# A change to a kernel

A Trainium2 kernel in raw Bass. Each change is traced through the code before it is run; then its result is given, and at the end why.

## The inputs

The reference program's inputs, by name, type and shape:

~~~text
L0_attn_x: float32 [4, 1024, 128]
L0_attn_Wq: float32 [128, 128]
L0_attn_bq: float32 [128]
L0_attn_Wk: float32 [128, 128]
L0_attn_bk: float32 [128]
L0_attn_Wv: float32 [128, 128]
L0_attn_bv: float32 [128]
L0_attn_Wo: float32 [128, 128]
L0_attn_bo: float32 [128]
L0_ffn_weight: float32 [128, 128]
L0_ffn_bias: float32 [128]
L0_ffn_delta_w: float32 [128, 4]
L0_ffn_delta_act: float32 [1]
~~~

## The kernel

This version passes the check below. Parts that the changes do not touch are left out, as marked.

~~~python
import math
from contextlib import ExitStack
import concourse.bass as bass
from concourse import mybir
F32 = mybir.dt.float32
BF16 = mybir.dt.bfloat16
I32 = mybir.dt.int32
ALU = mybir.AluOpType
ACT = mybir.ActivationFunctionType
AX = mybir.AxisListType
B, L, D = 4, 1024, 128
HEADS, HD = 16, 8
SLOTS = 4
HPS = HEADS // SLOTS
HALF = L // 2
KT = L // 128
HALVES = 2 * SLOTS
TOTAL_HALVES = B * HALVES
PAIRS = 16
TERMS = [(0, 0), (0, 1), (0, 2), (1, 0), (1, 1), (2, 0)]
PROD_ROWS = HD * len(TERMS)
BIAS_ROWS = 3
SHIFT_ROWS = 2
MAX_K = PROD_ROWS + BIAS_ROWS
EXP_K = MAX_K + SHIFT_ROWS
ODD = 64
VW = 32
BLK = 32
NBLK = D // BLK
FP4_MAX = 6.0
TINY = 1e-30
EPS = 1e-5
EXPONENT = 0x7F800000
ROUND = 1.5 * 2.0 ** 23 * 0.5
QSCALE = 1.0 / math.sqrt(HD)
V_TAIL = ["sums_inverted", "attended", "residual1", "stats1", "moments1", "normed1", "amax", "amax_kept", "power", "scale",
          "inverse", "factor", "clipped", "exponents", "rounder", "residual2", "stats2", "moments2", "normed2"]
G_TAIL = ["x_biased", "var1", "rstd1", "z", "normed1_biased", "rounded_up", "rounded", "quantised", "var2", "rstd2"]
def v_tail(tb, step):
    return tb * len(V_TAIL) + V_TAIL.index(step) + 1
def g_tail(tb, step):
    return tb * len(G_TAIL) + G_TAIL.index(step) + 1
def max_slot(k):
    return (2 * k + (k >= 8)) % 3
def exp_slot(k):
    return (2 * k + 1 + (k >= 8)) % 3
OTHER_SLOT = 16 % 3
def layer(nc, x, Wq, bq, Wk, bk, Wv, bv, Wo, bo, Wf, bf_, dw, da, key_rows, one_rows, ident_f, ident_b, out):
    q_rows = nc.dram_tensor("query_rows", (B, PROD_ROWS, HEADS, L), BF16, kind="Internal").ap()
    k_rows = nc.dram_tensor("key_rows_scratch", (B, PROD_ROWS, HEADS, L), BF16, kind="Internal").ap()
    shift_dram = nc.dram_tensor("shift_scratch", (TOTAL_HALVES, 32, 128), BF16, kind="Internal").ap()
    heads_dram = nc.dram_tensor("head_outputs", (B, SLOTS, 128, L), F32, kind="Internal").ap()
    ctx = ExitStack()
    with ctx:
        def sb(name, shape, dt=F32):
            return ctx.enter_context(nc.sbuf_tensor(name, shape, dt))
        def sem(name):
            return ctx.enter_context(nc.semaphore(name))
        q_stack = sb("q_stack", [128, SLOTS, HPS, L], BF16)
        k_stack = sb("k_stack", [128, SLOTS, HPS, HALF], BF16)
        v_stage = sb("v_stage", [128, SLOTS, KT, HPS, VW])
        probs = sb("probs", [128, PAIRS, 2, HALF])
        neg_max = sb("neg_max", [128, 2, 16])
        shift_parts = sb("shift_parts", [128, 32], BF16)
        shift_turned = sb("shift_turned", [128, 32], BF16)
        heads_sb = sb("heads_sb", [128, 2, HALF])
        x_in = sb("x_in", [128, KT, D])
        xT = sb("xT", [128, L])
        q_full = sb("q_full", [128, L])
        k_full = sb("k_full", [128, L])
        rest = sb("rest", [128, L])
# ... lines 72 to 74 left out
        numer = sb("numer", [128, L])
        denom = sb("denom", [128, L])
        x_res = sb("x_res", [128, KT, D])
        res = sb("res", [128, KT, D])
        stats = sb("stats", [128, KT, 6])
        moments = sb("moments", [128, KT, 2])
        var_eps = sb("var_eps", [128, KT])
        rstd = sb("rstd", [128, KT])
        normed = sb("normed", [128, KT, D])
        normed_b = sb("normed_b", [128, KT, D])
        amax = sb("amax", [128, KT * NBLK])
        power = sb("power", [128, KT * NBLK])
        scale = sb("scale", [128, KT * NBLK])
        inv = sb("inv", [128, KT * NBLK])
        z = sb("z", [128, KT, D])
        rounder = denom[:, :].rearrange("p (t d) -> p t d", t=KT)
        xq = sb("xq", [128, KT, D], BF16)
        xqT = sb("xqT", [128, L], BF16)
        w_in = res[:, 0:4, :]
        wT = sb("wT", [128, 4, D])
        wf, wf_z, wf_g, wfT = (normed[:, n, :] for n in range(4))
        wf_small = sb("wf_small", [128, 5, NBLK])
        wf_parts = sb("wf_parts", [128, 3, D], BF16)
        idf = sb("idf", [128, 128])
        idb = sb("idb", [128, 128], BF16)
        bias_cols = sb("bias_cols", [128, 3])
        bias_all = sb("bias_all", [128, 3, D])
# ... lines 102 to 107 left out
        psum = ctx.enter_context(nc.psum_tensor("psum", [128, 8, 512], F32))
        head_sum = psum[:, 6:8, :]
        def ring(s):
            return psum[:, 2 * s:2 * s + 2, :]
        w_loaded = sem("w_loaded")
        consts_loaded = sem("consts_loaded")
        x_loaded = sem("x_loaded")
        stack_loaded = [sem(f"stack_loaded{i}") for i in range(SLOTS)]
        stack_consts = sem("stack_consts")
        q_saved, k_saved = sem("q_saved"), sem("k_saved")
        shift_saved = sem("shift_saved")
        shift_loaded = [sem(f"shift_loaded{i}") for i in range(2)]
# ... lines 120 to 123 left out
        max_ready, max_taken = sem("max_ready"), sem("max_taken")
        scores_ready, probs_ready = sem("scores_ready"), sem("probs_ready")
# ... lines 126 to 128 left out
        xT_ready, xT_copied = sem("xT_ready"), sem("xT_copied")
        q_ready, q_copied, k_ready, k_copied = sem("q_ready"), sem("q_copied"), sem("k_ready"), sem("k_copied")
        v_ready, v_copied = sem("v_ready"), sem("v_copied")
        parts_v, parts_g = sem("parts_v"), sem("parts_g")
        tail_v, tail_g = sem("tail_v"), sem("tail_g")
        o_ready, xqT_ready, xqT_copied, f_ready = sem("o_ready"), sem("xqT_ready"), sem("xqT_copied"), sem("f_ready")
        prep_v, prep_w, prep_wf, prep_act = sem("prep_v"), sem("prep_w"), sem("prep_wf"), sem("prep_act")
        ones_set = sem("ones_set")
        W_LOADS, CONST_LOADS = 16 * 5, 16 * 9
        def has_max(h):
            return h + 2 < TOTAL_HALVES
        block = ctx.enter_context(nc.Block())
        @block.sync
        def _(sp):
            def load_x(nb):
                if not (isinstance(nb, int) and nb == 0):
                    sp.wait_ge(xT_ready, nb)
                sp.dma_start(x_in[:, :, :], x[nb, :, :].rearrange("(t p) d -> p t d", p=128)).then_inc(x_loaded, 16)
            def save_parts(nb, rows, parts, done, count):
                sp.wait_ge(parts_g, nb * 4 + count)
                for t, term in enumerate(TERMS):
                    part = term[0] if rows is q_rows else term[1]
                    sp.dma_start(rows[nb, HD * t:HD * (t + 1), :, :].rearrange("d h t -> h d t"),
                                 parts[:, part, :]).then_inc(done, 16)
            def load_stack(nb, slot):
                if not (isinstance(nb, int) and nb == 0):
                    sp.wait_ge(scores_ready, (nb - 1) * HALVES * PAIRS + (2 * slot + 2) * PAIRS)
                sp.wait_ge(q_saved, (nb + 1) * 16 * len(TERMS))
                sp.wait_ge(k_saved, (nb + 1) * 16 * len(TERMS))
                hs = slice(HPS * slot, HPS * (slot + 1))
                for n, row in enumerate((0, ODD)):
                    sp.dma_start(q_stack[row:row + PROD_ROWS, slot, :, :], q_rows[nb, :, hs, :])\
                      .then_inc(stack_loaded[slot], 16)
                    sp.dma_start(k_stack[row:row + PROD_ROWS, slot, :, :],
                                 k_rows[nb, :, hs, n * HALF:(n + 1) * HALF]).then_inc(stack_loaded[slot], 16)
            def place_shift(b, h):
                H = b * HALVES + h
                slot, qh = h // 2, h % 2
                sp.wait_ge(shift_trn, H + 1)
                sp.dma_start(shift_dram[H, :, :].rearrange("c (g r) -> g c r", g=4), shift_turned[:, :])\
                  .then_inc(shift_saved, 16)
                sp.wait_ge(shift_saved, 16 * (H + 1))
                src = shift_dram[H, :, :].rearrange("(s h t) q -> s h (t q)", s=2, h=HPS)
                for row in (MAX_K, ODD + MAX_K):
                    sp.dma_start(q_stack[row:row + SHIFT_ROWS, slot, :, qh * HALF:(qh + 1) * HALF], src)\
                      .then_inc(shift_loaded[h % 2], 16)
            def save_heads(b, h):
                sp.wait_ge(heads_copied, b * HALVES + h + 1)
                sp.dma_start(heads_dram[b, h // 2, :, (h % 2) * HALF:(h % 2 + 1) * HALF], heads_sb[:, h % 2, :])\
                  .then_inc(heads_saved[h % 2], 16)
            def load_residual(tb):
                if not (isinstance(tb, int) and tb == 0):
                    sp.wait_ge(max_taken, (tb + 1) * HALVES * PAIRS)
                sp.dma_start(x_res[:, :, :], x[tb, :, :].rearrange("(t p) d -> p t d", p=128))\
                  .then_inc(x_res_loaded, 16)
            def load_heads(tb):
                for p in range(2):
                    sp.wait_ge(heads_saved[p], 16 * SLOTS * (tb + 1))
                if not (isinstance(tb, int) and tb == 0):
                    sp.wait_ge(scores_ready, (tb + 1) * HALVES * PAIRS)
                rows = heads_dram[tb, :, :, :].rearrange("s (h r) t -> (s h) r t", r=VW)
                sp.dma_start(denom[:, :], rows[:, HD:2 * HD, :]).then_inc(heads_loaded, 16)
                sp.dma_start(numer[:, :], rows[:, 0:HD, :]).then_inc(heads_loaded, 16)
            def store_out(tb):
                sp.wait_ge(tail_v, v_tail(tb, "normed2"))
                sp.dma_start(out[tb, :, :].rearrange("(t p) d -> p t d", p=128), res[:, :, :])\
                  .then_inc(res_free, 16)
            load_x(0)
            sp.dma_start(idf[:, :], ident_f).then_inc(w_loaded, 16)
            for n, w in enumerate((Wq, Wk, Wv, Wo)):
                sp.dma_start(w_in[:, n, :], w).then_inc(w_loaded, 16)
            sp.dma_start(bias_cols[:, 0:1], bq.rearrange("(p o) -> p o", o=1)).then_inc(consts_loaded, 16)
            sp.dma_start(bias_cols[:, 1:2], bk.rearrange("(p o) -> p o", o=1)).then_inc(consts_loaded, 16)
            sp.dma_start(wf, Wf).then_inc(consts_loaded, 16)
            sp.dma_start(deltas[:, 0:NBLK], dw).then_inc(consts_loaded, 16)
            sp.dma_start(deltas[:, NBLK:NBLK + 1], da.partition_broadcast(128)).then_inc(consts_loaded, 16)
            for n, v in enumerate((bv, bo, bf_)):
                sp.dma_start(bias_all[:, n, :], v.partition_broadcast(128)).then_inc(consts_loaded, 16)
            sp.dma_start(idb[:, :], ident_b).then_inc(consts_loaded, 16)
            for n, row in enumerate((0, ODD)):
                sp.dma_start(q_stack[row + PROD_ROWS:row + MAX_K, :, :, :], one_rows).then_inc(stack_consts, 16)
                sp.dma_start(k_stack[row + PROD_ROWS:row + EXP_K, :, :, :],
                             key_rows[:, :, :, n * HALF:(n + 1) * HALF].rearrange("r s h t -> r (s h) t"))\
                  .then_inc(stack_consts, 16)
            save_parts(0, q_rows, q_parts, q_saved, 2)
            save_parts(0, k_rows, k_parts, k_saved, 4)
            for slot in range(SLOTS):
                load_stack(0, slot)
            place_shift(0, 0)
            def batch_row(b, first, last):
# ... lines 219 to 250 left out
            load_residual(B - 1)
            load_heads(B - 1)
            store_out(B - 1)
            sp.wait_ge(res_free, 16 * (B + 1))
        @block.tensor
        def _(pe):
            def scores_unit(dst, stat, mov, rows):
                for n, row in enumerate((0, ODD)):
                    mm = nc.tensor.matmul(dst[:, n, :], stat(row, row + rows), mov(row, row + rows),
                                          start=True, stop=True)
                return mm
            def max_unit(h, k, s):
                slot, head, qt = h // 2, k // 4, k % 4
                q0 = (h % 2) * HALF + qt * 128
                scores_unit(ring(s), lambda a, z: q_stack[a:z, slot, head, q0:q0 + 128],
                            lambda a, z: k_stack[a:z, slot, head, :], MAX_K).then_inc(max_ready, 1)
            def exp_unit(h, k, s):
                slot, qh, tp, head = h // 2, h % 2, k // 4, k % 4
                scores_unit(ring(s), lambda a, z: k_stack[a:z, slot, head, tp * 128:(tp + 1) * 128],
                            lambda a, z: q_stack[a:z, slot, head, qh * HALF:(qh + 1) * HALF], EXP_K)\
                    .then_inc(scores_ready, 1)
            def weigh_values(b, h, kt):
                H = b * HALVES + h
                slot = h // 2
                pe.wait_ge(probs_ready, H * PAIRS + 4 * (kt // 2) + 4)
                if kt == 0:
                    if h % 2 == 0:
                        pe.wait_ge(v_staged, b * SLOTS + slot + 1)
                    if not (isinstance(H, int) and H < 2):
                        pe.wait_ge(heads_copied, H - 1)
                for head in range(HPS):
                    mm = nc.tensor.matmul(head_sum[32 * head:32 * head + VW, h % 2, :],
                                          v_stage[:, slot, kt, head, :],
                                          probs[:, 4 * (kt // 2) + head, kt % 2, :],
                                          start=(kt == 0), stop=(kt == KT - 1))
                mm.then_inc(pv_done, 1)
            def turn_x(nb, s):
                pe.wait_ge(x_loaded, 16 * (nb + 1))
                for t in range(KT):
                    mm = nc.tensor.transpose(ring(s)[:, t // 4, (t % 4) * 128:(t % 4 + 1) * 128],
                                             x_in[:, t, :], idf[:, :])
                mm.then_inc(xT_ready, 1)
            def project(nb, s, w, ready):
                pe.wait_ge(xT_copied, nb + 1)
                for n in range(2):
                    mm = nc.tensor.matmul(ring(s)[:, n, :], wT[:, w, :], xT[:, n * 512:(n + 1) * 512],
                                          start=True, stop=True)
                mm.then_inc(ready, 1)
            def project_values(nb, s):
                pe.wait_ge(xT_copied, nb + 1)
                for t in range(KT):
                    mm = nc.tensor.matmul(ring(s)[:, t // 4, (t % 4) * 128:(t % 4 + 1) * 128],
                                          xT[:, t * 128:(t + 1) * 128], wT[:, 2, :], start=True, stop=True)
                mm.then_inc(v_ready, 1)
            def project_out(tb, s):
                pe.wait_ge(tail_v, v_tail(tb, "attended"))
                for t in range(KT):
                    mm = nc.tensor.matmul(ring(s)[:, t // 4, (t % 4) * 128:(t % 4 + 1) * 128],
                                          numer[:, t * 128:(t + 1) * 128], wT[:, 3, :], start=True, stop=True)
                mm.then_inc(o_ready, 1)
            def turn_quantised(tb, s):
                pe.wait_ge(tail_g, g_tail(tb, "quantised"))
                dst = ring(s)[:, 0, :].bitcast(BF16)
                for t in range(KT):
                    mm = nc.tensor.transpose(dst[:, t * 128:(t + 1) * 128], xq[:, t, :], idb[:, :])
                mm.then_inc(xqT_ready, 1)
            def linear(tb, s):
                pe.wait_ge(xqT_copied, tb + 1)
                for t in range(KT):
                    for n in range(3):
                        mm = nc.tensor.matmul(ring(s)[:, t // 4, (t % 4) * 128:(t % 4 + 1) * 128],
                                              xqT[:, t * 128:(t + 1) * 128], wf_parts[:, n, :],
                                              start=(n == 0), stop=(n == 2))
                mm.then_inc(f_ready, 1)
            pe.wait_ge(w_loaded, W_LOADS)
            turn_x(0, 0)
            for n in range(4):
                mm = nc.tensor.transpose(psum[:, 6, n * 128:(n + 1) * 128], w_in[:, n, :], idf[:, :])
            mm.then_inc(prep_w, 1)
            pe.wait_ge(prep_v, 1)
            project(0, 1, 0, q_ready)
            project(0, 2, 1, k_ready)
            project_values(0, 0)
            pe.wait_ge(prep_wf, 1)
            nc.tensor.transpose(psum[:, 7, 0:128], wf_z, idf[:, :]).then_inc(prep_w, 1)
            pe.wait_ge(stack_consts, 16 * 4)
            pe.wait_ge(stack_loaded[0], 16 * 4)
            for m in range(2 * PAIRS):
                if m == 0:
                    pe.wait_ge(v_copied, 1)
                elif m == 1:
                    pe.wait_ge(q_copied, 1)
                elif m == 2:
                    pe.wait_ge(k_copied, 1)
                else:
                    pe.wait_ge(max_taken, m - 2)
                max_unit(m // PAIRS, m % PAIRS, m % 3)
            def batch_row(b, first, last):
                nb, tb = b + 1, b - 1
                for h in range(HALVES):
                    H = b * HALVES + h
                    with_max = not last or h + 2 < HALVES
                    mb, mh = (b, h + 2) if h + 2 < HALVES else (nb, h + 2 - HALVES)
                    other = [not last, not last, not last, not first, not last, False, not first, not first][h]
                    for k in range(PAIRS):
                        g = H * PAIRS + k
                        if with_max:
                            if k == 0 and mh % 2 == 0:
                                pe.wait_ge(stack_loaded[mh // 2], (mb + 1) * 16 * 4)
                            if first and h == 0 and k < 2:
                                pe.wait_ge(max_taken, 2 * PAIRS - 1)
                            elif k == 8:
                                pe.wait_ge(max_taken, g + 2 * PAIRS)
                            else:
                                pe.wait_ge(probs_ready, g - 1)
                            if k == 9 and other:
                                wait_other(b, h)
                            max_unit(mh, k, max_slot(k))
                        if k == 0:
                            pe.wait_ge(shift_loaded[h % 2], 32 * ((b * HALVES + h) // 2 + 1)
                                       if isinstance(b, int) else 32 * (b * SLOTS + h // 2 + 1))
                        if k == 8:
                            pe.wait_ge(probs_ready, g)
                        elif with_max:
                            pe.wait_ge(max_taken, g + 2 * PAIRS)
                        else:
                            if k == 0:
                                pe.wait_ge(max_taken, TOTAL_HALVES * PAIRS)
                            pe.wait_ge(probs_ready, g - 2)
                            if k == 10 and other:
# ... lines 381 to 406 left out
            def wait_other(b, h):
                nb, tb = b + 1, b - 1
                if h == 0:
                    pe.wait_ge(xT_copied, nb + 1)
                if h == 1:
                    pe.wait_ge(q_copied, nb + 1)
                if h == 2:
                    pe.wait_ge(k_copied, nb + 1)
                if h == 3:
                    pe.wait_ge(tail_v, v_tail(tb, "residual1"))
                if h == 4:
                    pe.wait_ge(v_copied, nb + 1)
                if h == 6:
                    pe.wait_ge(xqT_copied, tb + 1)
                if h == 7:
                    pe.wait_ge(tail_v, v_tail(tb, "residual2"))
# ... lines 423 to 426 left out
            for kt in (KT - 2, KT - 1):
                weigh_values(B - 1, HALVES - 1, kt)
            pe.wait_ge(probs_ready, TOTAL_HALVES * PAIRS)
            project_out(B - 1, 0)
            turn_quantised(B - 1, 1)
            linear(B - 1, 2)
        @block.scalar
        def _(act):
            def flat(t):
                return t.rearrange("p a b -> p (a b)")
            def copy_xT(nb, s):
                act.wait_ge(xT_ready, nb + 1)
                if not (isinstance(nb, int) and nb == 0):
                    act.wait_ge(v_ready, nb)
                nc.scalar.activation(xT[:, :], flat(ring(s)), ACT.Identity).then_inc(xT_copied, 1)
            def copy_q(nb, s):
                act.wait_ge(q_ready, nb + 1)
                if not (isinstance(nb, int) and nb == 0):
                    act.wait_ge(parts_g, 4 * nb)
                nc.scalar.activation(q_full[:, :], flat(ring(s)), ACT.Identity,
                                     bias=bias_cols[:, 2:3], scale=QSCALE).then_inc(q_copied, 1)
            def copy_k(nb, s):
                act.wait_ge(k_ready, nb + 1)
                if not (isinstance(nb, int) and nb == 0):
                    act.wait_ge(parts_g, 4 * nb)
                nc.scalar.activation(k_full[:, :].rearrange("p (e t r) -> p e t r", e=2, r=128),
                                     flat(ring(s)).rearrange("p (t e r) -> p e t r", e=2, r=128),
                                     ACT.Identity, bias=bias_cols[:, 1:2]).then_inc(k_copied, 1)
            def copy_v(nb, s):
                act.wait_ge(v_ready, nb + 1)
                if not (isinstance(nb, int) and nb == 0):
                    act.wait_ge(v_staged, nb * SLOTS)
                nc.scalar.activation(flat(v_full[:, :, :]), flat(ring(s)), ACT.Identity).then_inc(v_copied, 1)
            def copy_xqT(tb, s):
                act.wait_ge(xqT_ready, tb + 1)
                nc.scalar.activation(xqT[:, :], ring(s)[:, 0, :].bitcast(BF16), ACT.Identity).then_inc(xqT_copied, 1)
            def copy_heads(b, h):
                H = b * HALVES + h
                act.wait_ge(pv_done, (H + 1) * KT)
                if not (isinstance(H, int) and H < 2):
                    act.wait_ge(heads_saved[h % 2], 16 * (b * SLOTS + h // 2))
                nc.scalar.activation(heads_sb[:, h % 2, :], head_sum[:, h % 2, :], ACT.Identity)\
                    .then_inc(heads_copied, 1)
            act.wait_ge(consts_loaded, CONST_LOADS)
            nc.scalar.activation(tanhs[:, :], deltas[:, :], ACT.Tanh, scale=4.0).then_inc(prep_act, 1)
            act.wait_ge(prep_act, 1)
            nc.scalar.activation(tweak[:, :], tanhs[:, :], ACT.Exp, scale=0.5 * math.log(2.0)).then_inc(prep_act, 1)
            nc.scalar.activation(bias_cols[:, 2:3], bias_cols[:, 0:1], ACT.Identity, scale=QSCALE)\
                .then_inc(prep_act, 1)
# ... lines 476 to 480 left out
            def batch_row(b, first, last):
                nb, tb = b + 1, b - 1
                for h in range(HALVES):
                    H = b * HALVES + h
                    for k in range(PAIRS):
                        act.wait_ge(scores_ready, H * PAIRS + k + 1)
                        if not (first and h == 0):
                            act.wait_ge(pv_done, (H - 1) * KT + 2 * (k // 4) + 2)
# ... lines 489 to 510 left out
            copy_xqT(B - 1, 1)
        @block.vector
        def _(dve):
            def flat(t):
                return t.rearrange("p a b -> p (a b)")
            def blocks(t):
                return t[:, :, :].rearrange("p t (n e) -> p (t n) e", e=BLK)
            def take_max(mb, mh, k, s):
                Hm = mb * HALVES + mh
                dve.wait_ge(max_ready, Hm * PAIRS + k + 1)
                if k == 0 and not (isinstance(Hm, int) and Hm < 2):
                    dve.wait_ge(shift_lo, Hm - 1)
                nc.vector.tensor_reduce(neg_max[:, mh % 2, k:k + 1], flat(ring(s)), op=ALU.max, axis=AX.X,
                                        negate=True).then_inc(max_taken, 1)
            def shift_high(b, h):
                H = b * HALVES + h
                dve.wait_ge(max_taken, (H + 1) * PAIRS)
                if not (isinstance(H, int) and H == 0):
                    dve.wait_ge(shift_trn, H)
                nc.vector.tensor_copy(shift_parts[:, 0:16], neg_max[:, h % 2, :]).then_inc(shift_hi, 1)
            def shift_turn(b, h):
                H = b * HALVES + h
                dve.wait_ge(shift_lo, H + 1)
                if not (isinstance(H, int) and H == 0):
                    dve.wait_ge(shift_saved, 16 * H)
                nc.vector.transpose(shift_turned[:, :], shift_parts[:, :]).then_inc(shift_trn, 1)
            def q_hi(nb):
                dve.wait_ge(q_copied, nb + 1)
                if not (isinstance(nb, int) and nb == 0):
                    dve.wait_ge(q_saved, nb * 16 * len(TERMS))
                nc.vector.tensor_copy(q_parts[:, 0, :], q_full[:, :]).then_inc(parts_v, 1)
            def q_mid(nb):
                dve.wait_ge(parts_g, 4 * nb + 1)
                nc.vector.tensor_copy(q_parts[:, 1, :], rest[:, :]).then_inc(parts_v, 1)
            def k_hi(nb):
                dve.wait_ge(k_copied, nb + 1)
                if not (isinstance(nb, int) and nb == 0):
                    dve.wait_ge(k_saved, nb * 16 * len(TERMS))
                nc.vector.tensor_copy(k_parts[:, 0, :], k_full[:, :]).then_inc(parts_v, 1)
            def k_mid(nb):
                dve.wait_ge(parts_g, 4 * nb + 3)
                nc.vector.tensor_copy(k_parts[:, 1, :], rest[:, :]).then_inc(parts_v, 1)
            def invert_sums(tb):
                dve.wait_ge(heads_loaded, 32 * (tb + 1))
                nc.vector.reciprocal(denom[:, :], denom[:, :]).then_inc(tail_v, 1)
            def attended(tb):
                dve.wait_ge(tail_v, v_tail(tb, "sums_inverted"))
                nc.vector.tensor_tensor(numer[:, :], numer[:, :], denom[:, :], ALU.mult).then_inc(tail_v, 1)
            def residual1(tb, s):
                dve.wait_ge(o_ready, tb + 1)
                dve.wait_ge(tail_g, g_tail(tb, "x_biased"))
                dve.wait_ge(res_free, 16 * (tb + 1))
                nc.vector.tensor_tensor(flat(res[:, :, :]), flat(ring(s)), flat(x_res[:, :, :]), ALU.add)\
                    .then_inc(tail_v, 1)
            def row_stats(tb, after, done):
                dve.wait_ge(tail_v, v_tail(tb, after))
                for t in range(KT):
                    last = nc.vector.bn_stats(stats[:, t, :], res[:, t, :])
                last.then_inc(tail_v, 1)
            def wait_stats(tb, which):
                dve.wait_ge(tail_v, v_tail(tb, which))
            def row_moments():
                for t in range(KT):
                    last = nc.vector.bn_aggr(moments[:, t, :], stats[:, t, :])
                last.then_inc(tail_v, 1)
            def normalise(tb, g_step, dst):
                dve.wait_ge(tail_g, g_tail(tb, g_step))
                for t in range(KT):
                    last = nc.vector.tensor_scalar(dst[:, t, :], res[:, t, :], moments[:, t, 0:1], rstd[:, t:t + 1],
                                                   ALU.subtract, ALU.mult)
                last.then_inc(tail_v, 1)
            def block_amax(tb):
                dve.wait_ge(tail_v, v_tail(tb, "normed1"))
                nc.vector.tensor_reduce(amax[:, :], blocks(normed), op=ALU.max, axis=AX.X,
                                        apply_absolute_value=True).then_inc(tail_v, 1)
            def amax_kept(tb):
                dve.wait_ge(tail_v, v_tail(tb, "amax"))
                nc.vector.tensor_scalar(amax[:, :], amax[:, :], TINY, None, ALU.max).then_inc(tail_v, 1)
            def block_power(tb):
                dve.wait_ge(tail_v, v_tail(tb, "amax_kept"))
                nc.vector.tensor_scalar(power[:, :].bitcast(I32), amax[:, :].bitcast(I32), EXPONENT, None,
                                        ALU.bitwise_and).then_inc(tail_v, 1)
            def block_scale(tb):
                dve.wait_ge(tail_v, v_tail(tb, "power"))
                nc.vector.tensor_scalar(scale[:, :], power[:, :], 0.25, None, ALU.mult).then_inc(tail_v, 1)
            def block_inverse(tb):
                dve.wait_ge(tail_v, v_tail(tb, "scale"))
                nc.vector.reciprocal(inv[:, :], scale[:, :]).then_inc(tail_v, 1)
            def block_factor(tb):
                dve.wait_ge(tail_v, v_tail(tb, "inverse"))
                nc.vector.tensor_scalar(inv[:, :], inv[:, :], inv_tweak[:, 0:1], None, ALU.mult).then_inc(tail_v, 1)
            def clip(tb):
                dve.wait_ge(tail_g, g_tail(tb, "z"))
                nc.vector.tensor_scalar(flat(z[:, :, :]), flat(z[:, :, :]), FP4_MAX, -FP4_MAX, ALU.min, ALU.max)\
                    .then_inc(tail_v, 1)
            def exponents(tb):
                dve.wait_ge(tail_v, v_tail(tb, "clipped"))
                nc.vector.tensor_scalar(flat(rounder[:, :, :]).bitcast(I32), flat(z[:, :, :]).bitcast(I32),
                                        EXPONENT, None, ALU.bitwise_and).then_inc(tail_v, 1)
            def make_rounder(tb):
                dve.wait_ge(tail_v, v_tail(tb, "exponents"))
                nc.vector.tensor_scalar(flat(rounder[:, :, :]), flat(rounder[:, :, :]), 1.0, ROUND, ALU.max, ALU.mult)\
                    .then_inc(tail_v, 1)
            def residual2(tb, s):
                dve.wait_ge(f_ready, tb + 1)
                dve.wait_ge(tail_g, g_tail(tb, "normed1_biased"))
                nc.vector.scalar_tensor_tensor(out=flat(res[:, :, :]), in0=flat(ring(s)),
                                               scalar=tweak[:, NBLK:NBLK + 1], in1=flat(normed_b[:, :, :]),
                                               op0=ALU.mult, op1=ALU.add).then_inc(tail_v, 1)
            done = [0]
            def chain(ins):
                done[0] += 1
                ins.then_inc(prep_v, 1)
                dve.wait_ge(prep_v, done[0])
            dve.wait_ge(prep_w, 1)
            chain(nc.vector.tensor_copy(flat(wT[:, :, :]), psum[:, 6, :]))
            nc.vector.memset(eps_t[:, :], EPS).then_inc(res_free, 16)
            nc.vector.memset(minus_half[:, :], -0.5)
            nc.vector.memset(v_stage[:, :, :, :, :].rearrange("p s t h c -> p (s t h) c")[:, :, HD:VW], 1.0)\
                .then_inc(ones_set, 1)
            q_hi(0)
            q_mid(0)
# ... lines 633 to 757 left out
            normalise(tb, "rstd2", res)
        @block.gpsimd
        def _(pool):
            def flat(t):
                return t.rearrange("p a b -> p (a b)")
            def blocks(t):
                return t[:, :, :].rearrange("p t (n e) -> p (t n) e", e=BLK)
            each = [128, KT * NBLK, BLK]
            def shift_low(b, h):
                H = b * HALVES + h
                pool.wait_ge(shift_hi, H + 1)
                nc.gpsimd.tensor_tensor(shift_parts[:, 16:32], neg_max[:, h % 2, :], shift_parts[:, 0:16],
                                        ALU.subtract).then_inc(shift_lo, 1)
            def q_rest(nb):
                pool.wait_ge(parts_v, 4 * nb + 1)
                if not (isinstance(nb, int) and nb == 0):
                    pool.wait_ge(parts_g, 4 * nb)
                nc.gpsimd.tensor_tensor(rest[:, :], q_full[:, :], q_parts[:, 0, :], ALU.subtract).then_inc(parts_g, 1)
            def q_lo(nb):
                pool.wait_ge(parts_v, 4 * nb + 2)
                nc.gpsimd.tensor_tensor(q_parts[:, 2, :], rest[:, :], q_parts[:, 1, :], ALU.subtract)\
                    .then_inc(parts_g, 1)
            def k_rest(nb):
                pool.wait_ge(parts_v, 4 * nb + 3)
                pool.wait_ge(parts_g, 4 * nb + 2)
                nc.gpsimd.tensor_tensor(rest[:, :], k_full[:, :], k_parts[:, 0, :], ALU.subtract).then_inc(parts_g, 1)
            def k_lo(nb):
                pool.wait_ge(parts_v, 4 * nb + 4)
                nc.gpsimd.tensor_tensor(k_parts[:, 2, :], rest[:, :], k_parts[:, 1, :], ALU.subtract)\
                    .then_inc(parts_g, 1)
            def stage_values(nb, slot):
                pool.wait_ge(v_copied, nb + 1)
                if not (isinstance(nb, int) and nb == 0):
                    pool.wait_ge(pv_done, (nb - 1) * HALVES * KT + (2 * slot + 2) * KT)
                cols = slice(slot * HPS * HD, (slot + 1) * HPS * HD)
                for t in range(KT):
                    last = nc.gpsimd.tensor_tensor(
                        v_stage[:, slot, t, :, 0:HD], v_full[:, t, cols].rearrange("p (h d) -> p h d", d=HD),
                        bias_all[:, 0, cols].rearrange("p (h d) -> p h d", d=HD), ALU.add)
                last.then_inc(v_staged, 1)
            def x_biased(tb):
                pool.wait_ge(x_res_loaded, 16 * (tb + 1))
                nc.gpsimd.tensor_tensor(x_res[:, :, :], x_res[:, :, :],
                                        bias_all[:, 1:2, :].broadcast_to([128, KT, D]), ALU.add).then_inc(tail_g, 1)
            def root(tb, v_step, g_step):
                pool.wait_ge(tail_v, v_tail(tb, v_step))
                nc.gpsimd.tensor_tensor(var_eps[:, :], moments[:, :, 1], eps_t[:, :], ALU.add).then_inc(tail_g, 1)
                pool.wait_ge(tail_g, g_tail(tb, g_step))
                nc.gpsimd.tensor_tensor(rstd[:, :], var_eps[:, :], minus_half[:, :], ALU.pow).then_inc(tail_g, 1)
            def make_z(tb):
                pool.wait_ge(tail_v, v_tail(tb, "factor"))
                nc.gpsimd.tensor_tensor(blocks(z), blocks(normed), inv[:, :].unsqueeze(2).broadcast_to(each),
                                        ALU.mult).then_inc(tail_g, 1)
            def normed1_biased(tb):
                nc.gpsimd.tensor_tensor(normed_b[:, :, :], normed[:, :, :],
                                        bias_all[:, 2:3, :].broadcast_to([128, KT, D]), ALU.add).then_inc(tail_g, 1)
            def round_up(tb):
                pool.wait_ge(tail_v, v_tail(tb, "rounder"))
                nc.gpsimd.tensor_tensor(flat(z[:, :, :]), flat(z[:, :, :]), flat(rounder[:, :, :]), ALU.add)\
                    .then_inc(tail_g, 1)
            def round_back(tb):
                pool.wait_ge(tail_g, g_tail(tb, "rounded_up"))
                nc.gpsimd.tensor_tensor(flat(z[:, :, :]), flat(z[:, :, :]), flat(rounder[:, :, :]), ALU.subtract)\
                    .then_inc(tail_g, 1)
            def quantised(tb):
                pool.wait_ge(tail_g, g_tail(tb, "rounded"))
                nc.gpsimd.tensor_tensor(blocks(xq), blocks(z), scale[:, :].unsqueeze(2).broadcast_to(each),
                                        ALU.mult).then_inc(tail_g, 1)
            q_rest(0)
            q_lo(0)
            k_rest(0)
            k_lo(0)
            pool.wait_ge(ones_set, 1)
            for slot in range(SLOTS):
                stage_values(0, slot)
# ... lines 833 to 879 left out
def kernel(L0_attn_x, L0_attn_Wq, L0_attn_bq, L0_attn_Wk, L0_attn_bk, L0_attn_Wv, L0_attn_bv, L0_attn_Wo,
# ... lines 881 to 883 left out
    import concourse.bacc as bacc
    from concourse.bass_utils import run_bass_kernel_spmd
    bf16 = ml_dtypes.bfloat16
    f32 = np.float32
    slopes = np.power(f32(2.0), np.linspace(-4.0, -0.3, HEADS).astype(f32)).astype(f32)
    bias = -(slopes[:, None] * np.arange(L, dtype=f32)[None, :]).astype(f32)
    bias = bias.reshape(HEADS, KT // 2, 2, 128).transpose(0, 2, 1, 3).reshape(HEADS, L)
    rows = []
    for _ in range(BIAS_ROWS):
        rows.append(bias.astype(bf16))
        bias = bias - rows[-1].astype(f32)
    rows += [np.ones((HEADS, L), bf16)] * SHIFT_ROWS
    key_rows = np.stack(rows).reshape(EXP_K - PROD_ROWS, SLOTS, HPS, L)
    one_rows = np.ones((BIAS_ROWS, SLOTS, HPS, L), bf16)
    arrays = {
        "x": L0_attn_x, "Wq": L0_attn_Wq, "bq": L0_attn_bq, "Wk": L0_attn_Wk, "bk": L0_attn_bk, "Wv": L0_attn_Wv,
        "bv": L0_attn_bv, "Wo": L0_attn_Wo, "bo": L0_attn_bo, "Wf": L0_ffn_weight, "bf": L0_ffn_bias,
        "dw": L0_ffn_delta_w, "da": L0_ffn_delta_act,
        "key_rows": key_rows, "one_rows": one_rows, "ident_f": np.eye(128, dtype=f32), "ident_b": np.eye(128, dtype=bf16),
    }
    arrays = {f"in_{k}": np.ascontiguousarray(v) for k, v in arrays.items()}
    nc = bacc.Bacc("TRN2", target_bir_lowering=False, num_devices=1)
    ins = [nc.dram_tensor(n, a.shape, mybir.dt.from_np(a.dtype), kind="ExternalInput").ap() for n, a in arrays.items()]
    out = nc.dram_tensor("out", (B, L, D), F32, kind="ExternalOutput").ap()
    layer(nc, *ins, out)
# ... lines 909 to 911 left out
~~~

## The check

Each version is built for the chip and then run in the instruction-level simulator with its race detector on. The run must end, and the outputs must be finite and agree with the reference within bounds. A version can fail by a data race, a semaphore race, a deadlock, NaN or inf, wrong values, a read of memory that it has not written, or a refusal by the build. The simulator fills memory that was never written with NaN and refuses most reads of bytes that still belong to an earlier tile.

## Change 1, to the kernel above

~~~diff
--- before.py
+++ after.py
@@ -21,9 +21,8 @@
 PROD_ROWS = HD * len(TERMS)
 BIAS_ROWS = 3
 SHIFT_ROWS = 2
-MAX_K = PROD_ROWS + BIAS_ROWS
-EXP_K = MAX_K + SHIFT_ROWS
-ODD = 64
+BIAS_END = PROD_ROWS + BIAS_ROWS
+MAX_K = 128 - SHIFT_ROWS
 VW = 32
 BLK = 32
 NBLK = D // BLK
@@ -45,7 +44,7 @@
 def exp_slot(k):
     return (2 * k + 1 + (k >= 8)) % 3
 OTHER_SLOT = 16 % 3
-def layer(nc, x, Wq, bq, Wk, bk, Wv, bv, Wo, bo, Wf, bf_, dw, da, key_rows, one_rows, ident_f, ident_b, out):
+def layer(nc, x, Wq, bq, Wk, bk, Wv, bv, Wo, bo, Wf, bf_, dw, da, bias_rows, one_rows, ident_f, ident_b, out):
     q_rows = nc.dram_tensor("query_rows", (B, PROD_ROWS, HEADS, L), BF16, kind="Internal").ap()
     k_rows = nc.dram_tensor("key_rows_scratch", (B, PROD_ROWS, HEADS, L), BF16, kind="Internal").ap()
     shift_dram = nc.dram_tensor("shift_scratch", (TOTAL_HALVES, 32, 128), BF16, kind="Internal").ap()
@@ -57,7 +56,7 @@
         def sem(name):
             return ctx.enter_context(nc.semaphore(name))
         q_stack = sb("q_stack", [128, SLOTS, HPS, L], BF16)
-        k_stack = sb("k_stack", [128, SLOTS, HPS, HALF], BF16)
+        k_stack = sb("k_stack", [128, SLOTS, HPS, L], BF16)
         v_stage = sb("v_stage", [128, SLOTS, KT, HPS, VW])
         probs = sb("probs", [128, PAIRS, 2, HALF])
         neg_max = sb("neg_max", [128, 2, 16])
@@ -80,19 +79,20 @@
         moments = sb("moments", [128, KT, 2])
         var_eps = sb("var_eps", [128, KT])
         rstd = sb("rstd", [128, KT])
-        normed = sb("normed", [128, KT, D])
-        normed_b = sb("normed_b", [128, KT, D])
+        normed = q_full[:, :].rearrange("p (t d) -> p t d", t=KT)
+        normed_b = x_res
         amax = sb("amax", [128, KT * NBLK])
         power = sb("power", [128, KT * NBLK])
         scale = sb("scale", [128, KT * NBLK])
         inv = sb("inv", [128, KT * NBLK])
-        z = sb("z", [128, KT, D])
+        z = x_in
         rounder = denom[:, :].rearrange("p (t d) -> p t d", t=KT)
-        xq = sb("xq", [128, KT, D], BF16)
-        xqT = sb("xqT", [128, L], BF16)
+        rest_b = rest[:, :].bitcast(BF16)
+        xq = rest_b[:, 0:L].rearrange("p (t d) -> p t d", t=KT)
+        xqT = rest_b[:, L:2 * L]
         w_in = res[:, 0:4, :]
         wT = sb("wT", [128, 4, D])
-        wf, wf_z, wf_g, wfT = (normed[:, n, :] for n in range(4))
+        wf, wf_z, wf_g, wfT = (numer[:, n * D:(n + 1) * D] for n in range(4))
         wf_small = sb("wf_small", [128, 5, NBLK])
         wf_parts = sb("wf_parts", [128, 3, D], BF16)
         idf = sb("idf", [128, 128])
@@ -133,7 +133,7 @@
         tail_v, tail_g = sem("tail_v"), sem("tail_g")
         o_ready, xqT_ready, xqT_copied, f_ready = sem("o_ready"), sem("xqT_ready"), sem("xqT_copied"), sem("f_ready")
         prep_v, prep_w, prep_wf, prep_act = sem("prep_v"), sem("prep_w"), sem("prep_wf"), sem("prep_act")
-        ones_set = sem("ones_set")
+        ones_set, zeros_set = sem("ones_set"), sem("zeros_set")
         W_LOADS, CONST_LOADS = 16 * 5, 16 * 9
         def has_max(h):
             return h + 2 < TOTAL_HALVES
@@ -141,8 +141,10 @@
         @block.sync
         def _(sp):
             def load_x(nb):
-                if not (isinstance(nb, int) and nb == 0):
-                    sp.wait_ge(xT_ready, nb)
+                if isinstance(nb, int) and nb == 1:
+                    sp.wait_ge(xT_ready, 1)
+                elif not (isinstance(nb, int) and nb == 0):
+                    sp.wait_ge(scores_ready, (nb - 1) * HALVES * PAIRS)
                 sp.dma_start(x_in[:, :, :], x[nb, :, :].rearrange("(t p) d -> p t d", p=128)).then_inc(x_loaded, 16)
             def save_parts(nb, rows, parts, done, count):
                 sp.wait_ge(parts_g, nb * 4 + count)
@@ -156,11 +158,8 @@
                 sp.wait_ge(q_saved, (nb + 1) * 16 * len(TERMS))
                 sp.wait_ge(k_saved, (nb + 1) * 16 * len(TERMS))
                 hs = slice(HPS * slot, HPS * (slot + 1))
-                for n, row in enumerate((0, ODD)):
-                    sp.dma_start(q_stack[row:row + PROD_ROWS, slot, :, :], q_rows[nb, :, hs, :])\
-                      .then_inc(stack_loaded[slot], 16)
-                    sp.dma_start(k_stack[row:row + PROD_ROWS, slot, :, :],
-                                 k_rows[nb, :, hs, n * HALF:(n + 1) * HALF]).then_inc(stack_loaded[slot], 16)
+                sp.dma_start(q_stack[0:PROD_ROWS, slot, :, :], q_rows[nb, :, hs, :]).then_inc(stack_loaded[slot], 16)
+                sp.dma_start(k_stack[0:PROD_ROWS, slot, :, :], k_rows[nb, :, hs, :]).then_inc(stack_loaded[slot], 16)
             def place_shift(b, h):
                 H = b * HALVES + h
                 slot, qh = h // 2, h % 2
@@ -169,16 +168,15 @@
                   .then_inc(shift_saved, 16)
                 sp.wait_ge(shift_saved, 16 * (H + 1))
                 src = shift_dram[H, :, :].rearrange("(s h t) q -> s h (t q)", s=2, h=HPS)
-                for row in (MAX_K, ODD + MAX_K):
-                    sp.dma_start(q_stack[row:row + SHIFT_ROWS, slot, :, qh * HALF:(qh + 1) * HALF], src)\
-                      .then_inc(shift_loaded[h % 2], 16)
+                sp.dma_start(q_stack[MAX_K:128, slot, :, qh * HALF:(qh + 1) * HALF], src)\
+                  .then_inc(shift_loaded[h % 2], 16)
             def save_heads(b, h):
                 sp.wait_ge(heads_copied, b * HALVES + h + 1)
                 sp.dma_start(heads_dram[b, h // 2, :, (h % 2) * HALF:(h % 2 + 1) * HALF], heads_sb[:, h % 2, :])\
                   .then_inc(heads_saved[h % 2], 16)
             def load_residual(tb):
                 if not (isinstance(tb, int) and tb == 0):
-                    sp.wait_ge(max_taken, (tb + 1) * HALVES * PAIRS)
+                    sp.wait_ge(max_taken, (tb + 1) * HALVES * PAIRS + 2 * PAIRS)
                 sp.dma_start(x_res[:, :, :], x[tb, :, :].rearrange("(t p) d -> p t d", p=128))\
                   .then_inc(x_res_loaded, 16)
             def load_heads(tb):
@@ -205,11 +203,10 @@
             for n, v in enumerate((bv, bo, bf_)):
                 sp.dma_start(bias_all[:, n, :], v.partition_broadcast(128)).then_inc(consts_loaded, 16)
             sp.dma_start(idb[:, :], ident_b).then_inc(consts_loaded, 16)
-            for n, row in enumerate((0, ODD)):
-                sp.dma_start(q_stack[row + PROD_ROWS:row + MAX_K, :, :, :], one_rows).then_inc(stack_consts, 16)
-                sp.dma_start(k_stack[row + PROD_ROWS:row + EXP_K, :, :, :],
-                             key_rows[:, :, :, n * HALF:(n + 1) * HALF].rearrange("r s h t -> r (s h) t"))\
-                  .then_inc(stack_consts, 16)
+            sp.wait_ge(zeros_set, 2)
+            sp.dma_start(q_stack[PROD_ROWS:BIAS_END, :, :, :], one_rows).then_inc(stack_consts, 16)
+            sp.dma_start(k_stack[PROD_ROWS:BIAS_END, :, :, :], bias_rows).then_inc(stack_consts, 16)
+            sp.dma_start(k_stack[MAX_K:128, :, :, :], one_rows[0:SHIFT_ROWS, :, :, :]).then_inc(stack_consts, 16)
             save_parts(0, q_rows, q_parts, q_saved, 2)
             save_parts(0, k_rows, k_parts, k_saved, 4)
             for slot in range(SLOTS):
@@ -254,21 +251,20 @@
             sp.wait_ge(res_free, 16 * (B + 1))
         @block.tensor
         def _(pe):
-            def scores_unit(dst, stat, mov, rows):
-                for n, row in enumerate((0, ODD)):
-                    mm = nc.tensor.matmul(dst[:, n, :], stat(row, row + rows), mov(row, row + rows),
-                                          start=True, stop=True)
-                return mm
             def max_unit(h, k, s):
                 slot, head, qt = h // 2, k // 4, k % 4
                 q0 = (h % 2) * HALF + qt * 128
-                scores_unit(ring(s), lambda a, z: q_stack[a:z, slot, head, q0:q0 + 128],
-                            lambda a, z: k_stack[a:z, slot, head, :], MAX_K).then_inc(max_ready, 1)
+                for n in range(2):
+                    mm = nc.tensor.matmul(ring(s)[:, n, :], q_stack[0:MAX_K, slot, head, q0:q0 + 128],
+                                          k_stack[0:MAX_K, slot, head, n * 512:(n + 1) * 512], start=True, stop=True)
+                mm.then_inc(max_ready, 1)
             def exp_unit(h, k, s):
                 slot, qh, tp, head = h // 2, h % 2, k // 4, k % 4
-                scores_unit(ring(s), lambda a, z: k_stack[a:z, slot, head, tp * 128:(tp + 1) * 128],
-                            lambda a, z: q_stack[a:z, slot, head, qh * HALF:(qh + 1) * HALF], EXP_K)\
-                    .then_inc(scores_ready, 1)
+                for n in range(2):
+                    kt = 2 * tp + n
+                    mm = nc.tensor.matmul(ring(s)[:, n, :], k_stack[:, slot, head, kt * 128:(kt + 1) * 128],
+                                          q_stack[:, slot, head, qh * HALF:(qh + 1) * HALF], start=True, stop=True)
+                mm.then_inc(scores_ready, 1)
             def weigh_values(b, h, kt):
                 H = b * HALVES + h
                 slot = h // 2
@@ -333,8 +329,8 @@
             project_values(0, 0)
             pe.wait_ge(prep_wf, 1)
             nc.tensor.transpose(psum[:, 7, 0:128], wf_z, idf[:, :]).then_inc(prep_w, 1)
-            pe.wait_ge(stack_consts, 16 * 4)
-            pe.wait_ge(stack_loaded[0], 16 * 4)
+            pe.wait_ge(stack_consts, 16 * 3)
+            pe.wait_ge(stack_loaded[0], 16 * 2)
             for m in range(2 * PAIRS):
                 if m == 0:
                     pe.wait_ge(v_copied, 1)
@@ -356,7 +352,7 @@
                         g = H * PAIRS + k
                         if with_max:
                             if k == 0 and mh % 2 == 0:
-                                pe.wait_ge(stack_loaded[mh // 2], (mb + 1) * 16 * 4)
+                                pe.wait_ge(stack_loaded[mh // 2], (mb + 1) * 16 * 2)
                             if first and h == 0 and k < 2:
                                 pe.wait_ge(max_taken, 2 * PAIRS - 1)
                             elif k == 8:
@@ -367,8 +363,7 @@
                                 wait_other(b, h)
                             max_unit(mh, k, max_slot(k))
                         if k == 0:
-                            pe.wait_ge(shift_loaded[h % 2], 32 * ((b * HALVES + h) // 2 + 1)
-                                       if isinstance(b, int) else 32 * (b * SLOTS + h // 2 + 1))
+                            pe.wait_ge(shift_loaded[h % 2], 16 * (b * SLOTS + h // 2 + 1))
                         if k == 8:
                             pe.wait_ge(probs_ready, g)
                         elif with_max:
@@ -449,9 +444,8 @@
                 act.wait_ge(k_ready, nb + 1)
                 if not (isinstance(nb, int) and nb == 0):
                     act.wait_ge(parts_g, 4 * nb)
-                nc.scalar.activation(k_full[:, :].rearrange("p (e t r) -> p e t r", e=2, r=128),
-                                     flat(ring(s)).rearrange("p (t e r) -> p e t r", e=2, r=128),
-                                     ACT.Identity, bias=bias_cols[:, 1:2]).then_inc(k_copied, 1)
+                nc.scalar.activation(k_full[:, :], flat(ring(s)), ACT.Identity, bias=bias_cols[:, 1:2])\
+                    .then_inc(k_copied, 1)
             def copy_v(nb, s):
                 act.wait_ge(v_ready, nb + 1)
                 if not (isinstance(nb, int) and nb == 0):
@@ -459,7 +453,7 @@
                 nc.scalar.activation(flat(v_full[:, :, :]), flat(ring(s)), ACT.Identity).then_inc(v_copied, 1)
             def copy_xqT(tb, s):
                 act.wait_ge(xqT_ready, tb + 1)
-                nc.scalar.activation(xqT[:, :], ring(s)[:, 0, :].bitcast(BF16), ACT.Identity).then_inc(xqT_copied, 1)
+                nc.scalar.activation(xqT, ring(s)[:, 0, :].bitcast(BF16), ACT.Identity).then_inc(xqT_copied, 1)
             def copy_heads(b, h):
                 H = b * HALVES + h
                 act.wait_ge(pv_done, (H + 1) * KT)
@@ -514,7 +508,7 @@
             def flat(t):
                 return t.rearrange("p a b -> p (a b)")
             def blocks(t):
-                return t[:, :, :].rearrange("p t (n e) -> p (t n) e", e=BLK)
+                return t.rearrange("p t (n e) -> p (t n) e", e=BLK)
             def take_max(mb, mh, k, s):
                 Hm = mb * HALVES + mh
                 dve.wait_ge(max_ready, Hm * PAIRS + k + 1)
@@ -622,6 +616,8 @@
                 done[0] += 1
                 ins.then_inc(prep_v, 1)
                 dve.wait_ge(prep_v, done[0])
+            nc.vector.memset(k_stack[:, :, :, :].rearrange("p s h t -> p (s h t)").bitcast(F32), 0.0)\
+                .then_inc(zeros_set, 1)
             dve.wait_ge(prep_w, 1)
             chain(nc.vector.tensor_copy(flat(wT[:, :, :]), psum[:, 6, :]))
             nc.vector.memset(eps_t[:, :], EPS).then_inc(res_free, 16)
@@ -761,7 +757,7 @@
             def flat(t):
                 return t.rearrange("p a b -> p (a b)")
             def blocks(t):
-                return t[:, :, :].rearrange("p t (n e) -> p (t n) e", e=BLK)
+                return t.rearrange("p t (n e) -> p (t n) e", e=BLK)
             each = [128, KT * NBLK, BLK]
             def shift_low(b, h):
                 H = b * HALVES + h
@@ -806,7 +802,7 @@
                 nc.gpsimd.tensor_tensor(rstd[:, :], var_eps[:, :], minus_half[:, :], ALU.pow).then_inc(tail_g, 1)
             def make_z(tb):
                 pool.wait_ge(tail_v, v_tail(tb, "factor"))
-                nc.gpsimd.tensor_tensor(blocks(z), blocks(normed), inv[:, :].unsqueeze(2).broadcast_to(each),
+                nc.gpsimd.tensor_tensor(blocks(z[:, :, :]), blocks(normed), inv[:, :].unsqueeze(2).broadcast_to(each),
                                         ALU.mult).then_inc(tail_g, 1)
             def normed1_biased(tb):
                 nc.gpsimd.tensor_tensor(normed_b[:, :, :], normed[:, :, :],
@@ -821,8 +817,10 @@
                     .then_inc(tail_g, 1)
             def quantised(tb):
                 pool.wait_ge(tail_g, g_tail(tb, "rounded"))
-                nc.gpsimd.tensor_tensor(blocks(xq), blocks(z), scale[:, :].unsqueeze(2).broadcast_to(each),
+                nc.gpsimd.tensor_tensor(blocks(xq), blocks(z[:, :, :]), scale[:, :].unsqueeze(2).broadcast_to(each),
                                         ALU.mult).then_inc(tail_g, 1)
+            nc.gpsimd.memset(q_stack[:, :, :, :].rearrange("p s h t -> p (s h t)").bitcast(F32), 0.0)\
+                .then_inc(zeros_set, 1)
             q_rest(0)
             q_lo(0)
             k_rest(0)
@@ -887,19 +885,17 @@
     f32 = np.float32
     slopes = np.power(f32(2.0), np.linspace(-4.0, -0.3, HEADS).astype(f32)).astype(f32)
     bias = -(slopes[:, None] * np.arange(L, dtype=f32)[None, :]).astype(f32)
-    bias = bias.reshape(HEADS, KT // 2, 2, 128).transpose(0, 2, 1, 3).reshape(HEADS, L)
     rows = []
     for _ in range(BIAS_ROWS):
         rows.append(bias.astype(bf16))
         bias = bias - rows[-1].astype(f32)
-    rows += [np.ones((HEADS, L), bf16)] * SHIFT_ROWS
-    key_rows = np.stack(rows).reshape(EXP_K - PROD_ROWS, SLOTS, HPS, L)
+    bias_rows = np.stack(rows).reshape(BIAS_ROWS, SLOTS, HPS, L)
     one_rows = np.ones((BIAS_ROWS, SLOTS, HPS, L), bf16)
     arrays = {
         "x": L0_attn_x, "Wq": L0_attn_Wq, "bq": L0_attn_bq, "Wk": L0_attn_Wk, "bk": L0_attn_bk, "Wv": L0_attn_Wv,
         "bv": L0_attn_bv, "Wo": L0_attn_Wo, "bo": L0_attn_bo, "Wf": L0_ffn_weight, "bf": L0_ffn_bias,
         "dw": L0_ffn_delta_w, "da": L0_ffn_delta_act,
-        "key_rows": key_rows, "one_rows": one_rows, "ident_f": np.eye(128, dtype=f32), "ident_b": np.eye(128, dtype=bf16),
+        "bias_rows": bias_rows, "one_rows": one_rows, "ident_f": np.eye(128, dtype=f32), "ident_b": np.eye(128, dtype=bf16),
     }
     arrays = {f"in_{k}": np.ascontiguousarray(v) for k, v in arrays.items()}
     nc = bacc.Bacc("TRN2", target_bir_lowering=False, num_devices=1)
~~~

### Trace

1. The diff, hunk by hunk.
- Constants: `BIAS_END` = 48+3 = 51, `MAX_K` = 126. `ODD` and `EXP_K` go.
- `k_stack` grows to `[128, SLOTS, HPS, L]` BF16.
- Aliases: `normed` on `q_full`, `normed_b` on `x_res`, `z` on `x_in`, `xq`/`xqT` on the two halves of `rest`, the four `wf` views on `numer`.
- New semaphore `zeros_set`.
- `load_x` and `load_residual`: changed waits.
- `load_stack`: 2 DMAs per slot instead of 4. `place_shift`: 1 load into `q_stack` instead of 2.
- Constant stack loads: 3 DMAs after `zeros_set` 2.
- `max_unit` contracts rows 0:126, `exp_unit` 0:128; PE counts become 16*3, 16*2 and 16 per shift.
- `copy_k` no longer permutes columns; the host bias drops the same permutation.
- Memsets of both stacks on DVE and Pool; `blocks` takes an AP.

2. Space. `k_stack` goes from 4*4*512*2 = 16 KiB to 32 KiB per partition. Removed: `normed` 4, `normed_b` 4, `z` 4, `xq` 2, `xqT` 2 KiB, together 16. Net growth is zero.

3. Are all 128 rows of both stacks written before the matmuls read them? Memsets cover both tensors and each increments `zeros_set`; SP waits 2 before the constant loads, and `load_stack` follows on that queue. Rows 0:48 come from `load_stack`, 48:51 from constants, 51:126 stay zero, and `k_stack` 126:128 gets ones. `q_stack` 126:128 comes from `place_shift`, awaited through `shift_loaded`. PE waits `stack_consts` 48, the three DMAs. `max_unit` stops at 126, so shift rows stay out of the maxima. The contraction is the same: 48 products, 3 bias rows, 2 shift rows. Operands start at partition 0 and outputs are 512 fp32, one bank each. The coverage is complete.

4. Counts. `stack_loaded[slot]` gains 32 per batch, matching `(mb + 1) * 16 * 2`. `shift_loaded[h % 2]` gains 16 per half, 4 halves of each parity per batch: h=0,b=0 waits 16; h=7,b=3 waits 16*(12+3+1) = 256 = 16 halves of that parity. These agree.

5. Key order. `exp_unit` with `kt = 2*tp + n` reads natural columns kt*128 into bank n; previously the permutation put tile 2*tp+n at half n, column tp*128. `weigh_values` uses `probs[:, 4*(kt//2)+head, kt%2, :]`, consistent with it. The bias now also lies in natural order. Values keep their meaning.

6. `normed` over `q_full`: can the next `copy_q` overwrite `normed` before its readers end? Batch b runs the tail of tb=b-1. `residual2` waits `g_tail(tb,"normed1_biased")`, the fifth Pool tail step, after z. PE's `wait_other` for h=7 waits `residual2` before going on, and the next projection of q lies at h=1 of the following batch. Conversely, `normalise` writes `q_full` after `o_ready` from h=3; the q and k splits were produced from h=1 and h=2, and `q_mid` waits on `q_rest`. The exact DVE order lies in left-out lines of `batch_row`; no printed line conflicts.

7. `rest` halves: `quantised` writes after `k_lo` on the Pool queue on the printed ordering; `k_lo` itself waits for `k_mid`. `copy_xqT` waits `xqT_ready`, downstream of `quantised`. The next `q_rest` needs a new `q_copied`, hence PE past `linear`. `numer`: the `wf` uses are preparation, and `load_heads(0)` waits for the saved heads of batch 0. No overlap appears in the printed lines.

8. `z` over `x_in`: `load_x(2)` waits `scores_ready` 128 and `load_x(3)` waits 256. At 256, batch 1's exponent units have passed PE's h=7 wait for `residual2(0)`, so z of tail 0 has been consumed. `make_z` of tail 0 follows `o_ready` at h=3, after `turn_x` at h=0. The positions of the `load_x` calls are left out.

9. `normed_b` over `x_res`: `sp.wait_ge(max_taken, (tb + 1) * HALVES * PAIRS + 2 * PAIRS)`. For tb=1 it is 2*128+32 = 288. The last 16 of those maxima belong to half 17, issued by PE in batch 1 at h=7; its k=9 unit follows `wait_other`, which needs `residual2(0)`. So reaching 288 implies that `normed_b` of tail 0 has been read. For tb=2 it is 3*128+32 = 416, likewise reachable: batch 2 issues maxima for halves 18 to 25, and halves 0..25 make 26*16 = 416.

10. Does the same hold for the last call? The printed end of SP is `load_residual(B - 1)`, tb=3: 4*128+32 = 544. How high does `max_taken` go? `take_max` increments it by 1 per `max_unit`, after `max_ready`. The PE prologue issues `range(2 * PAIRS)` = 32 units. Batches 0, 1 and 2 each issue 8*16 = 128, together 384. In the last batch `with_max = not last or h + 2 < HALVES` holds for h=0..5, giving 6*16 = 96. Total 32+384+96 = 512 = `TOTAL_HALVES * PAIRS`, the value PE itself waits for once the maxima are finished. Before the change this call waited exactly 512; now it needs 32 more.

11. Could something else raise the count? `take_max` is the only printed increment, and an extra take would wait for a `max_ready` beyond the 512 that PE's printed condition permits. The semaphore is absolute over the batches, as the formula `g + 2 * PAIRS` shows, so no reset helps. The clause `isinstance(tb, int) and tb == 0` does not exempt tb=3.

12. Consequence. SP stops before the DMA of `x_res` for batch 3, so `x_res_loaded` stays at 48. `x_biased(3)` waits 64, and `residual1(3)` waits its `tail_g` step. `load_heads(3)` sits behind the blocked wait on SP, so `heads_loaded` stays at 96 while `invert_sums(3)` waits 128. PE's `project_out(3)` waits "attended". SP, DVE, Pool and PE all wait, and nothing left can raise `max_taken`.

13. Weighing. The aliases close on the printed lines, subject to the omitted order of `batch_row`; a race there would be only possible. The wait for 544 against a ceiling of 512 is reached on every schedule that gets to the last tail. The forecast is a hang at SP's final `load_residual`.

Verdict before the run: it deadlocks (chance of passing: 3 in 100).

### Result

The version deadlocked.

~~~text
DeadlockException: Deadlock detected!
simulate(): machine quiescent with 53 timeline(s) still parked — deadlock:
  core 0 I-4686: parked on SemWait { wait: SyncWait { sync_type: semaphore, id: 138, ant_name: Some("tail_v"), wait_mode: sem_ge_imm, wait_value: Some(59), wait_reg: None }, receive_overhead_ns: 29 }
  core 0 I-541: parked on SemWait { wait: SyncWait { sync_type: semaphore, id: 119, ant_name: Some("max_taken"), wait_mode: sem_ge_imm, wait_value: Some(544), wait_reg: None }, receive_overhead_ns: 0 }
  core 0 I-6394: parked on SemWait { wait: SyncWait { sync_type: semaphore, id: 141, ant_name: Some("xqT_ready"), wait_mode: sem_ge_imm, wait_value: Some(4), wait_reg: None }, receive_overhead_ns: 8 }
[cut]
~~~

## Trying a fix

Step 10 found it: the `max_taken` wait for 544 is `load_residual(3)`, above the ceiling of 512; `tail_v` 59 ("attended") and `xqT_ready` 4 follow. The message is cut. A repair must still protect `normed_b`; waiting for its reader `residual2(tb - 1)` does so.

~~~diff
--- before.py
+++ after.py
@@ -177,5 +177,5 @@
             def load_residual(tb):
                 if not (isinstance(tb, int) and tb == 0):
-                    sp.wait_ge(max_taken, (tb + 1) * HALVES * PAIRS + 2 * PAIRS)
+                    sp.wait_ge(tail_v, v_tail(tb - 1, "residual2"))
                 sp.dma_start(x_res[:, :, :], x[tb, :, :].rearrange("(t p) d -> p t d", p=128))\
                   .then_inc(x_res_loaded, 16)
~~~

For `tb` = 3 the wait becomes 2 * 19 + 16 = 54, which the tail of batch 2 reaches without this load. `residual2` reads `normed_b` last, after Pool's `normed1_biased`, so the new `x_res` data cannot overtake a reader. Later `tail_v` increments follow the counted one through `row_stats`. The remaining risk is a race among the other aliases, notably `rest`, whose order rests partly on left-out lines; the deadlock could have hidden it. Chance of passing: 84 in 100.

The patched version stopped with an error in the simulator.

~~~text
ValueError: sem-ge-reg wait on semaphore #138 (tail_v) compares with register SP_tmp_226 = -3, which the hardware reads as unsigned 4294967293. A wait value must be between 0 and 2147483647.
~~~

### A second try, on top of the first

The first try named the right wait, but its patch fell short: it applied the new threshold to every call. The run stopped before it could show the last call. `SP_tmp_226` = -3 is `v_tail(-1, "residual2")`, -19 + 15 + 1, so `tb` is 0 but held in a register, and the `isinstance` clause does not exempt it. Likely the left-out SP `batch_row` makes that call. For `tb` 0, 1 and 2 the former `max_taken` counts, 160, 288 and 416, are the prologue's 32 maxima plus one, two and three batches of 128, so they can be reached, and step 9 shows that they cover `normed_b`. Only `B - 1` asks for 544. A repair must keep the counts and can use `tail_v` 54 for the printed call with the Python integer `B - 1`.

~~~diff
--- before.py
+++ after.py
@@ -176,6 +176,8 @@
                   .then_inc(heads_saved[h % 2], 16)
             def load_residual(tb):
-                if not (isinstance(tb, int) and tb == 0):
+                if isinstance(tb, int) and tb == B - 1:
                     sp.wait_ge(tail_v, v_tail(tb - 1, "residual2"))
+                elif not (isinstance(tb, int) and tb == 0):
+                    sp.wait_ge(max_taken, (tb + 1) * HALVES * PAIRS + 2 * PAIRS)
                 sp.dma_start(x_res[:, :, :], x[tb, :, :].rearrange("(t p) d -> p t d", p=128))\
                   .then_inc(x_res_loaded, 16)
~~~

No register now holds a negative threshold, and the deadlocked run had already got past the earlier `max_taken` waits. The last call waits for 54, which tail 2 reaches in batch 3 without this load, and `residual2(2)` has then read `normed_b`. The main risk left is a race on `rest` or another alias in the last tail, which neither run reached; its order partly rests on left-out lines. Chance of passing: 88 in 100.

The patched version passed the check.

The pass confirms that both kinds of call end and that the check finds no further fault; the patched version was not run on a chip. The patch cures the fault and keeps every alias. "step 9 shows that they cover `normed_b`" is too wide: step 9 treats 288 and 416. At `tb` 0 no earlier tail exists, so 160 orders more than this alias needs, and "A repair must keep the counts" is too strict: `normed_b` does not need that one. The caller in `batch_row` was inferred from the message; its lines are left out.

## Why change 1 failed

The deciding rule, a wait above the semaphore's final count, comes from the code. Before the change `normed_b` was a tensor of its own, so a reachable 512 had to guard only the tail's readers of `x_res`. A chip would hang too (not run); the Trainium skill's page on debugging hangs lists unsatisfiable semaphore waits as a cause.

The first try brought a second fault of its own. By its message a wait value must lie between 0 and 2147483647, so `v_tail(tb - 1, "residual2")`, which is -3 at `tb` 0, cannot serve a register that may hold 0.

The trace in hindsight. The forecast was right. Step 10 decided it, setting 544 against 32 + 384 + 96 = 512; step 12 followed it to PE's wait on "attended". The numbers recount: 288 and 416 in step 9, and `x_res_loaded` 48 against 64 and `heads_loaded` 96 against 128 in step 12.

Steps 6, 7 and 8 leaned on the left-out `batch_row` order: the place of the next q projection, "on the printed ordering" for `quantised` after `k_lo`, and the `load_x` calls. The deadlock did not settle those alias doubts. The patched version keeps the aliases and passed, so the check found no fault in them; that settles nothing about the chip.

To carry over. When a wait on a cumulative semaphore is raised, total the increments that can come before the wait is passed and compare them with the threshold of each call, the last one included, since the final batch may issue fewer units. If the replacement is computed from a loop index, compare its first value with zero as well.
